# A change to a kernel

A Trainium2 kernel in raw Bass. Each change is traced through the code before it is run; then its result is given, and at the end why.

## The inputs

From the reference program:

~~~python
kernel_name = 'mk_decoder_preln_d2_seqx_r8_2b75ac'
~~~

The reference program's inputs, by name, type and shape:

~~~text
x: float32 [1, 1024, 128]
ctx_1024: float32 [1, 6404, 128]
L0_attn_Wq: float32 [128, 128]
L0_attn_bq: float32 [128]
L0_attn_Wk: float32 [128, 128]
L0_attn_bk: float32 [128]
L0_attn_Wv: float32 [128, 128]
L0_attn_bv: float32 [128]
L0_attn_Wfb: float32 [256, 128]
L0_attn_bfb: float32 [128]
L0_attn_Wo: float32 [128, 128]
L0_attn_bo: float32 [128]
L0_attn_g1: float32 [128]
L0_attn_b1: float32 [128]
L0_attn_g2: float32 [128]
L0_attn_b2: float32 [128]
L0_xattn_Wq: float32 [128, 128]
L0_xattn_bq: float32 [128]
L0_xattn_Wk: float32 [128, 128]
L0_xattn_bk: float32 [128]
L0_xattn_Wv: float32 [128, 128]
L0_xattn_bv: float32 [128]
L0_xattn_gamma: float32 [128]
L0_xattn_beta: float32 [128]
L0_ffn_w_freq_real: float32 [128, 128]
L0_ffn_w_freq_imag: float32 [128, 128]
L0_ffn_bias: float32 [128]
L1_attn_q_proj: float32 [128, 128]
L1_attn_k_proj: float32 [128, 128]
L1_attn_v_proj: float32 [128, 128]
L1_attn_o_proj: float32 [128, 128]
L1_xattn_W: float32 [128, 128]
L1_xattn_b: float32 [128]
L1_ffn_W1: float32 [8, 128, 512]
L1_ffn_b1: float32 [8, 512]
L1_ffn_W2: float32 [8, 512, 128]
L1_ffn_b2: float32 [8, 128]
L1_ffn_gate_W: float32 [128, 8]
L1_ffn_shared_W: float32 [128, 128]
L1_ffn_shared_b: float32 [128]
L1_ffn_gamma: float32 [128]
L1_ffn_beta: float32 [128]
~~~

## The kernel

This version passes the check below. Parts that the changes do not touch are left out, as marked.

~~~python
from contextlib import ExitStack
import concourse.bass as bass
from concourse import mybir
ALU = mybir.AluOpType
ACT = mybir.ActivationFunctionType
AX = mybir.AxisListType
F32 = mybir.dt.float32
F16 = mybir.dt.float16
BF16 = mybir.dt.bfloat16
P = 128
TOKENS = 1024
TT = TOKENS // P
HALF = 512
HT = HALF // P
# ... lines 15 to 19 left out
HPG = HEADS // GROUPS
STRIP = 32
EXPERTS, HIDDEN = 8, 512
HC = HIDDEN // P
# ... lines 24 to 26 left out
SQ = ["ident", "L0_attn_Wq", "L0_attn_Wk", "L0_attn_Wv", "blocks", "wfb_f", "wfb_r", "L0_attn_Wo", "L0_xattn_Wq",
      "xwk_t", "L0_xattn_Wv", "wr", "wi", "cos", "sin", "nsin", "wqc_t", "wkc_t", "wvc_t", "woc_t", "w1x_t",
      "L1_xattn_W", "L1_ffn_shared_W"]
COLS = ["L0_attn_bq", "L0_attn_bk", "L0_attn_bv", "L0_attn_g1", "L0_attn_b1", "L0_attn_g2", "L0_attn_b2",
        "L0_xattn_bq", "L0_xattn_bk", "L1_xattn_b"]
ROWS = ["L0_attn_bfb", "L0_attn_bo", "L0_xattn_bv", "L0_xattn_gamma", "L0_xattn_beta", "L0_ffn_bias",
        "L1_ffn_shared_b", "L1_ffn_gamma", "L1_ffn_beta"]
WSCALE = 64.0
def decoder_kernel(nc, a, out):
    with ExitStack() as ctx:
        def sb(name, shape, dt=F32):
            return ctx.enter_context(nc.sbuf_tensor(name, shape, dt))
        def sem(name):
            return ctx.enter_context(nc.semaphore(name))
        PS = ctx.enter_context(nc.psum_tensor("PS", [P, 8, HALF], F32))
        X = sb("X", [P, TT, P])
        XN = sb("XN", [P, TT, P])
        XT = sb("XT", [P, TOKENS])
        NAT = sb("NAT", [P, TT, P])
        BIG = sb("BIG", [P, (KT + 1) * HALF])
# ... lines 47 to 52 left out
        RM = sb("RM", [P, 2, HALF])
        LS = sb("LS", [P, 2, HALF])
# ... lines 55 to 66 left out
        SQUARES = sb("SQUARES", [P, len(SQ), P])
        W = {n: SQUARES[:, k, :] for k, n in enumerate(SQ)}
        COLUMNS = sb("COLUMNS", [P, len(COLS)])
        C = {n: COLUMNS[:, k:k + 1] for k, n in enumerate(COLS)}
        ROWS_ALL = sb("ROWS_ALL", [P, len(ROWS), P])
        R = {n: ROWS_ALL[:, k, :] for k, n in enumerate(ROWS)}
# ... lines 73 to 86 left out
        ident = W["ident"]
# ... lines 88 to 94 left out
        def norm_stage(src, dst, eps, scale=1.0, bias=0.0, turn=True, loaded=None, alongside=None):
# ... lines 96 to 124 left out
                def _(pool):
                    for h in range(2):
                        own = slice(h * HT, (h + 1) * HT)
                        pool.wait_ge(s_var, 2 * n + h + 1)
                        pool.tensor_tensor(RS[:, own], VE[:, own], NEGHALF[:, own], ALU.pow).then_inc(s_rstd, 1)
# ... lines 130 to 133 left out
                    def _(pe):
                        for t in range(TT):
                            pe.wait_ge(s_normed, n * TT + t + 1)
                            pe.transpose(PS[:, t // HT, (t % HT) * P:(t % HT + 1) * P], dst[:, t, :],
                                         ident[:, :]).then_inc(s_turned, 1)
                    @block.scalar
                    def _(act):
                        for h in range(2):
                            act.wait_ge(s_turned, turns * TT + (h + 1) * HT)
                            act.activation(XT[:, h * HALF:(h + 1) * HALF], PS[:, h, :], ACT.Identity,
                                           bias=bias, scale=scale).then_inc(s_xt, 1)
        CN = work(0, KT, P)
# ... lines 146 to 149 left out
            def _(sp):
                sp.dma_start(X[:, :, :], a["x"][0].rearrange("(t p) d -> p t d", p=P)).then_inc(s_x, 16)
                sp.dma_start(SQUARES[:, 0:EARLY, :], a["squares"][:, 0:EARLY, :]).then_inc(s_sq, 16)
                sp.dma_start(CN, ctx_main).then_inc(s_ctx, 16)
                sp.dma_start(VTAIL[:, :], ctx_tail).then_inc(s_ctx, 16)
                sp.dma_start(SQUARES[:, EARLY:, :], a["squares"][:, EARLY:, :]).then_inc(s_late, 16)
                sp.dma_start(BF_ALL[:, :, :], a["bf_squares"]).then_inc(s_mask, 16)
            @block.scalar
            def _(act):
                act.dma_start(COLUMNS[:, :], a["columns"]).then_inc(s_vec, 16)
                act.dma_start(ROWS_ALL[:, :, :].rearrange("p k d -> p (k d)"), a["rows"].partition_broadcast(P)
                              ).then_inc(s_vec, 16)
            @block.gpsimd
            def _(pool):
                pool.memset(NEGHALF[:, :], -0.5).then_inc(s_const, 1)
                pool.memset(ONES[:, :], 1.0).then_inc(s_const, 1)
# ... lines 166 to 185 left out
        with nc.Block() as block:
# ... lines 187 to 209 left out
            def _(pool):
                for v in (LQ, LK, LV):
                    pool.memset(v[:, 0:2], 0.0).then_inc(s_pad, 1)
                    pool.memset(v[:, PADW - 2:PADW], 0.0).then_inc(s_pad, 1)
            @block.scalar
            def _(act):
                for i, (v, b) in enumerate(((LQ, "L0_attn_bq"), (LK, "L0_attn_bk"), (LV, "L0_attn_bv"))):
                    for h in range(2):
                        act.wait_ge(s_lp, 2 * i + h + 1)
                        act.activation(v[:, 2 + h * HALF:2 + (h + 1) * HALF], PS[:, 2 * i + h, :], ACT.Identity,
                                       bias=C[b][:, 0:1]).then_inc(s_lq, 1)
                for n in range(9):
                    act.wait_ge(s_lsc, n + 1)
                    act.activation(PR[:, n // 3, (n % 3) * CW:(n % 3 + 1) * CW], PS[:, n % 6, 0:CW],
                                   ACT.Copy).then_inc(s_lev, 1)
                for j in range(3):
                    act.wait_ge(s_lch, 3 + j)
                    act.activation(PR[:, j, :], PR[:, j, :], ACT.Exp, scale=float(HD) ** -0.5).then_inc(s_lexp, 1)
            @block.vector
            def _(dve):
                dve.wait_ge(s_lq, 4)
                dve.wait_ge(s_pad, 4)
                for j in range(3):
                    dve.tensor_tensor(PR[:, j, :], LQ[:, 1:PADW - 1], LK[:, j:j + TOKENS + 2],
                                      ALU.mult).then_inc(s_prod, 1)
# ... lines 235 to 243 left out
                dve.tensor_tensor(LM, PR[:, 0, :], PR[:, 1, :], ALU.add).then_inc(s_lch, 1)
                dve.wait_ge(s_lch, 6)
                dve.tensor_tensor(LM, LM, PR[:, 2, :], ALU.add).then_inc(s_lch, 1)
# ... lines 247 to 250 left out
                for j in range(3):
                    dve.tensor_tensor(PR[:, j, :], PR[:, j, :], LV[:, j:j + TOKENS + 2], ALU.mult).then_inc(s_lch, 1)
                dve.wait_ge(s_lch, 10)
                dve.tensor_tensor(LA, PR[:, 0, :], PR[:, 1, :], ALU.add).then_inc(s_lch, 1)
                dve.wait_ge(s_lch, 12)
                dve.tensor_tensor(LA, LA, PR[:, 2, :], ALU.add).then_inc(s_lch, 1)
                dve.wait_ge(s_lch, 13)
                dve.tensor_tensor(LA, LA, LM, ALU.mult).then_inc(s_la, 1)
                for h in range(2):
                    dve.wait_ge(s_lz, (h + 1) * HT)
                    dve.tensor_tensor(NAT[:, h * HT:(h + 1) * HT, :],
                                      PS[:, h, :].rearrange("p (t d) -> p t d", d=P),
                                      R["L0_attn_bfb"][:, :].unsqueeze(1).broadcast_to([P, HT, P]),
                                      ALU.add).then_inc(s_lzc, 1)
        norm_stage(NAT, NAT, 1e-6, scale=C["L0_attn_g2"][:, 0:1], bias=C["L0_attn_b2"][:, 0:1], alongside=late_loads)
        lin = {"n": 0}
        s_lin, s_linb, s_ling, s_linx, s_lwait = (sem(n) for n in ("linear_done", "linear_biased", "linear_gelu", "linear_added", "linear_weights"))
        def linear_stage(weight, bias_row, gelu, meanwhile=None):
# ... lines 269 to 272 left out
            with nc.Block() as block:
# ... lines 274 to 276 left out
                def _(pe):
                    for t in range(TT):
                        pe.matmul(PS[:, t // HT, (t % HT) * P:(t % HT + 1) * P], XT[:, t * P:(t + 1) * P],
                                  weight, start=True, stop=True).then_inc(s_lin, 1)
                @block.vector
                def _(dve):
                    for h in range(2):
                        dve.wait_ge(s_lin, n * TT + (h + 1) * HT)
                        dve.tensor_tensor(NAT[:, h * HT:(h + 1) * HT, :],
                                          PS[:, h, :].rearrange("p (t d) -> p t d", d=P),
                                          bias_row.unsqueeze(1).broadcast_to([P, HT, P]),
                                          ALU.add).then_inc(s_linb, 1)
                    for h in range(2):
# ... lines 290 to 294 left out
                        dve.tensor_tensor(v, v, NAT[:, h * HT:(h + 1) * HT, :], ALU.add).then_inc(s_linx, 1)
                if gelu:
                    @block.scalar
                    def _(act):
                        for h in range(2):
                            act.wait_ge(s_linb, 2 * n + h + 1)
                            v = NAT[:, h * HT:(h + 1) * HT, :]
                            act.activation(v, v, ACT.Gelu).then_inc(s_ling, 1)
        linear_stage(W["L0_attn_Wo"][:, :], R["L0_attn_bo"][:, :], True)
        LOTS = (KT + 3) // 4
        with nc.Block() as block:
            @block.tensor
            def _(pe):
                pe.wait_ge(s_ctx, 32)
                for b in range(LOTS):
                    if b >= 4:
                        pe.wait_ge(s_ctx_lo, b - 3)
                    for t in range(4 * b, min(4 * b + 4, KT)):
                        mm = pe.transpose(PS[:, b % 4, (t % 4) * P:(t % 4 + 1) * P], CN[:, t, :], ident[:, :])
                    mm.then_inc(s_ctx_turned, 1)
                pe.transpose(PS[:, 4, 0:TAIL], VTAIL[:, :], ident[0:TAIL, 0:TAIL]).then_inc(s_ctx_turned, 1)
# ... lines 316 to 321 left out
            def _(act):
                for b in range(LOTS + 1):
                    src, cols = part(b)
                    act.wait_ge(s_ctx_turned, b + 1)
                    act.activation(CTH[:, cols], src, ACT.Copy).then_inc(s_ctx_hi, 1)
            @block.vector
            def _(dve):
                for b in range(LOTS + 1):
                    src, cols = part(b)
                    dve.wait_ge(s_ctx_hi, b + 1)
                    dve.tensor_tensor(CTL[:, cols], src, CTH[:, cols], ALU.subtract).then_inc(s_ctx_lo, 1)
        s_q, s_qs, s_qf, s_qh, s_ql, s_cb, s_cbs = (sem(n) for n in (
            "cross_q", "cross_q_biased", "cross_q_folded", "cross_q_high", "cross_q_low", "cross_key_bias", "cross_key_bias_kept"))
        s_sc, s_scc, s_mx, s_mxf, s_mt, s_mr, s_dg, s_mb = (sem(n) for n in (
            "cross_scores", "cross_scores_copied", "cross_max", "cross_max_joined", "cross_max_turned",
            "cross_max_rows", "cross_max_diagonal", "cross_max_spread"))
        s_sub, s_pr, s_pv, s_sv, s_sp, s_ot = (sem(n) for n in (
            "cross_shifted", "cross_probs", "cross_values", "cross_sum_vector", "cross_sum_pool", "cross_out_turned"))
        s_va, s_vb = sem("values_in_a"), sem("values_in_b")
        s_l, s_rl, s_on, s_of = sem("cross_sums"), sem("cross_sum_recip"), sem("cross_out"), sem("cross_finished")
        QF = work(KT * HALF - TOKENS, TOKENS)
        CB = sb("CB", [P, TT])
        xc = {"n": 0}
        def query_stage(w_query, query_bias, w_fold, key_bias):
            n = xc["n"]
            with nc.Block() as block:
                @block.tensor
                def _(pe):
                    for h in range(2):
                        pe.matmul(PS[:, h, :], w_query, XT[:, h * HALF:(h + 1) * HALF], start=True,
                                  stop=True).then_inc(s_q, 1)
                    for h in range(2):
                        pe.wait_ge(s_qs, 2 * n + h + 1)
                        pe.matmul(PS[:, 2 + h, :], w_fold, QF[:, h * HALF:(h + 1) * HALF], start=True,
                                  stop=True).then_inc(s_qf, 1)
                    for t in range(TT):
                        mm = pe.matmul(PS[:, 4, t:t + 1], QF[:, t * P:(t + 1) * P], key_bias, start=True, stop=True)
                    mm.then_inc(s_cb, 1)
                @block.scalar
                def _(act):
                    for h in range(2):
                        act.wait_ge(s_q, 2 * n + h + 1)
                        act.activation(QF[:, h * HALF:(h + 1) * HALF], PS[:, h, :], ACT.Identity,
                                       bias=query_bias).then_inc(s_qs, 1)
                    for h in range(2):
                        act.wait_ge(s_qf, 2 * n + h + 1)
                        act.activation(QH[:, h * HALF:(h + 1) * HALF], PS[:, 2 + h, :], ACT.Copy).then_inc(s_qh, 1)
                @block.vector
                def _(dve):
                    for h in range(2):
                        dve.wait_ge(s_qh, 2 * n + h + 1)
                        dve.tensor_tensor(QL[:, h * HALF:(h + 1) * HALF], PS[:, 2 + h, :],
                                          QH[:, h * HALF:(h + 1) * HALF], ALU.subtract).then_inc(s_ql, 1)
                    dve.wait_ge(s_cb, n + 1)
                    dve.tensor_copy(CB[:, :], PS[:, 4, 0:TT]).then_inc(s_cbs, 1)
# ... lines 377 to 383 left out
        def attend_stage(values_of, scores_of):
# ... lines 385 to 406 left out
            with nc.Block() as block:
# ... lines 408 to 423 left out
                def _(pe):
# ... lines 425 to 452 left out
                    if v is not None:
# ... lines 454 to 460 left out
                        for k in range(HT):
                            for e in summed:
                                mm = pe.matmul(PS[:, 7, v * HT + k:v * HT + k + 1], LS[:, e, k * P:(k + 1) * P],
                                               ONES[:, 0:1], start=(e == summed[0]), stop=(e == 1))
                        mm.then_inc(s_l, 1)
                    if s is not None:
# ... lines 467 to 470 left out
                        for k in range(HT):
                            mm = pe.transpose(PS[:, 7, k * P:(k + 1) * P], RM[:, 0, k * P:(k + 1) * P], ident[:, :])
                        mm.then_inc(s_mt, 1)
# ... lines 474 to 511 left out
                def _(dve):
# ... lines 513 to 515 left out
                    def add(i, u, first):
# ... lines 517 to 519 left out
                        if first and k == 0:
                            dve.tensor_copy(LS[:, 0, :], slot(j)).then_inc(s_sv, 1)
                        else:
                            dve.wait_ge(s_sv, dbase + i * len(dsums) + k)
                            dve.tensor_tensor(LS[:, 0, :], slot(j), LS[:, 0, :], ALU.add).then_inc(s_sv, 1)
                    def maximum(i, u, first):
# ... lines 526 to 528 left out
                        if first and u < 2:
# ... lines 530 to 533 left out
                    def part(i, u, first):
                        if v is not None:
                            shift(i, u)
                            if u - 2 in dsums:
                                add(i, u - 2, first)
                            if u == STEP - 1:
                                for w in dsums:
                                    if w + 2 >= STEP:
                                        add(i, w, first)
                        if s is not None and not (first and u < max_lag):
                            maximum(i, u - max_lag, first)
                    in_steps(dve, part)
                    if v is not None:
                        dve.tensor_tensor(tail_slot, tail_slot, PS[0:TAIL, 6, :], ALU.subtract).then_inc(s_sub, 1)
                    if s is not None:
# ... lines 549 to 555 left out
                    if v is not None:
                        dve.wait_ge(s_l, nv + 1)
                        dve.reciprocal(RL[:, v * HT:(v + 1) * HT], PS[:, 7, v * HT:(v + 1) * HT]).then_inc(s_rl, 1)
                        if s is None:
                            keep_mix(dve)
                    if s is not None:
                        dve.wait_ge(s_mt, ns + 1)
                        dve.tensor_reduce(MX[:, :], PS[:, 7, :].rearrange("p (k q) -> p k q", q=P), AX.X,
# ... lines 564 to 566 left out
                        dve.tensor_tensor(MC[:, :], MX[:, :], cb, ALU.add).then_inc(s_mr, 1)
# ... lines 568 to 570 left out
                        for k in range(HT):
                            dve.tensor_scalar(DG[:, k, :], ident[:, :], MX[:, k:k + 1], None,
                                              ALU.mult).then_inc(s_dg, 1)
                        if v is not None:
                            keep_mix(dve)
                if v is not None:
                    @block.gpsimd
                    def _(pool):
                        def part(i, u, first):
# ... lines 580 to 584 left out
                            if first and k == 0:
                                pool.tensor_copy(LS[:, 1, :], slot(j)).then_inc(s_sp, 1)
                            else:
                                pool.wait_ge(s_sp, pbase + i * len(psums) + k)
                                pool.tensor_tensor(LS[:, 1, :], slot(j), LS[:, 1, :], ALU.add).then_inc(s_sp, 1)
                        in_steps(pool, part)
                        pool.wait_ge(s_pr, vbase + TILES)
                        pool.wait_ge(s_sp, pbase + STEPS * len(psums))
                        l = LS[0:TAIL, 1, :]
                        pool.tensor_tensor(l, tail_slot, l, ALU.add).then_inc(s_sp, 1)
        def attend():
# ... lines 596 to 606 stand in the diff
                        pe.matmul(PS[:, t // HT, (t % HT) * P:(t % HT + 1) * P], OT[:, t * P:(t + 1) * P],
                                  w_value, start=True, stop=True).then_inc(s_on, 1)
                @block.vector
                def _(dve):
                    for t in range(TT):
                        dve.wait_ge(s_on, n * TT + (t // HT + 1) * HT)
                        dve.tensor_scalar(NAT[:, t, :], PS[:, t // HT, (t % HT) * P:(t % HT + 1) * P],
                                          RL[:, t:t + 1], None, ALU.mult).then_inc(s_of, 1)
            xc["n"] += 1
# ... lines 616 to 623 left out
        KS = work16(8192, PAIRS_ALL, TOKENS)
        VA = work(12288, TT, HEADS, STRIP)
# ... lines 626 to 629 left out
        AT = [AT3[:, g, :] for g in range(GROUPS - 1)] + [OT[:, :]]
# ... lines 631 to 637 left out
        s_cq0, s_ck1, s_cv0 = (sem(n) for n in ("causal_q_cleared", "causal_k_ones", "causal_v_set"))
# ... lines 639 to 647 left out
        norm_stage(X, XN, 1e-5)
        query_stage(W["L0_xattn_Wq"][:, :], C["L0_xattn_bq"][:, 0:1], W["xwk_t"][:, :], C["L0_xattn_bk"][:, 0:1])
        attend()
        mix_stage(W["L0_xattn_Wv"][:, :], ones_in_values)
        s_ew = sem("elementwise_chain")
        ew = {"n": 0}
        def elementwise_stage(ops):
            with nc.Block() as block:
                @block.vector
                def _(dve):
                    for o, i0, i1, op in ops:
                        if ew["n"]:
                            dve.wait_ge(s_ew, ew["n"])
                        dve.tensor_tensor(o, i0, i1, op).then_inc(s_ew, 1)
                        ew["n"] += 1
        def over_tokens(row):
            return row[:, :].unsqueeze(1).broadcast_to([P, TT, P])
        N3, X3, XN3 = NAT[:, :, :], X[:, :, :], XN[:, :, :]
        elementwise_stage([(N3, N3, over_tokens(R["L0_xattn_bv"]), ALU.add), (N3, N3, XN3, ALU.add)])
        norm_stage(NAT, NAT, 1e-5, turn=False)
        elementwise_stage([(N3, N3, over_tokens(R["L0_xattn_gamma"]), ALU.mult),
                           (N3, N3, over_tokens(R["L0_xattn_beta"]), ALU.add), (X3, X3, N3, ALU.add)])
        s_fa, s_fac, s_fm, s_fmc = (sem(n) for n in ("mix_parts", "mix_parts_copied", "mix_matrix", "mix_matrix_copied"))
        with nc.Block() as block:
            block.gpsimd(clear_queries)
            @block.tensor
            def _(pe):
                pe.matmul(PS[:, 0, 0:P], W["wr"][:, :], W["cos"][:, :], start=True, stop=False)
                pe.matmul(PS[:, 0, 0:P], W["wi"][:, :], W["sin"][:, :], start=False, stop=True).then_inc(s_fa, 1)
                pe.matmul(PS[:, 1, 0:P], W["wi"][:, :], W["cos"][:, :], start=True, stop=False)
                pe.matmul(PS[:, 1, 0:P], W["wr"][:, :], W["nsin"][:, :], start=False, stop=True).then_inc(s_fa, 1)
                pe.wait_ge(s_fac, 2)
                pe.matmul(PS[:, 2, 0:P], AMT[:, 0, :], W["cos"][:, :], start=True, stop=False)
                pe.matmul(PS[:, 2, 0:P], AMT[:, 1, :], W["nsin"][:, :], start=False, stop=True).then_inc(s_fm, 1)
            @block.scalar
            def _(act):
                for k in range(2):
                    act.wait_ge(s_fa, k + 1)
                    act.activation(AMT[:, k, :], PS[:, k, 0:P], ACT.Copy).then_inc(s_fac, 1)
                act.wait_ge(s_fm, 1)
                act.activation(MIX[:, :], PS[:, 2, 0:P], ACT.Copy, scale=1.0 / P).then_inc(s_fmc, 1)
        norm_stage(X, XN, 1e-5)
        linear_stage(MIX[:, :], R["L0_ffn_bias"][:, :], False, lambda pool: ones_in_keys(pool, 0))
        norm_stage(X, XN, 1e-5)
        s_cp, s_ch, s_cr1, s_cm, s_cl, s_cv, s_cst, s_cst2 = (sem(n) for n in (
            "causal_projected", "causal_high", "causal_rest", "causal_middle", "causal_low", "causal_values",
            "causal_stacked", "causal_keys_high_stacked"))
        with nc.Block() as block:
# ... lines 696 to 709 left out
            def _(pool):
                ones_in_keys(pool, 1)
                stack(pool, KS, KP, 1, (0, 2, 4), ((s_ch, 4),), s_cst2)
            @block.tensor
            def _(pe):
                for u in range(4):
                    w = W["wqc_t"] if u < 2 else W["wkc_t"]
                    pe.matmul(PS[:, u, :], w[:, :], XT[:, (u % 2) * HALF:(u % 2 + 1) * HALF], start=True,
                              stop=True).then_inc(s_cp, 1)
                for t in range(TT):
                    pe.matmul(PS[:, 4 + t // HT, (t % HT) * P:(t % HT + 1) * P], XT[:, t * P:(t + 1) * P],
                              W["wvc_t"][:, :], start=True, stop=True).then_inc(s_cp, 1)
# ... lines 722 to 725 left out
            def _(act):
                for u in range(4):
                    act.wait_ge(s_cp, u + 1)
                    act.activation(parts(u)[0], PS[:, u, :], ACT.Copy).then_inc(s_ch, 1)
                for u in range(4):
                    act.wait_ge(s_cr1, u + 1)
                    act.activation(parts(u)[1], RST[:, u % 2, :], ACT.Copy).then_inc(s_cm, 1)
                stack(act, KS, KP, 1, (1, 5, 3), ((s_ch, 4), (s_cm, 4), (s_cl, 4)), s_cst)
# ... lines 734 to 758 left out
            def _(sp):
                stack(sp, QS, QP, 0, (0, 1, 3, 2, 5, 4), ((s_ch, 2), (s_cm, 2), (s_cl, 2)), s_cst)
        s_c1, s_c1m, s_c1j, s_c1k, s_c1n, s_c1q = (sem(n) for n in (
            "causal_rows", "causal_rows_used", "causal_row_max_joined", "causal_max_rest", "causal_max_part",
            "causal_q_with_max"))
        s_c2, s_c2e, s_c2v, s_c2a = (sem(n) for n in ("causal_scores", "causal_probs", "causal_mixed", "causal_mix_kept"))
        SHORT_AT_END = 2
        LOT = ([(g, 0) for g in range(GROUPS - SHORT_AT_END)] + [(g, 1) for g in range(GROUPS)]
# ... lines 767 to 782 left out
        def columns(h, k):
            first = max(0, k * P - h * HALF)
# ... lines 785 to 814 left out
        with nc.Block() as block:
            @block.tensor
            def _(pe):
                def pass1(j):
# ... lines 819 to 821 left out
                    if item[0] == "turn":
                        pe.wait_ge(s_c1n, 3 * (item[1] + 1))
                        for t in range(HT):
                            mm = pe.matmul(PS[0:3 * HPG, b, t * P:(t + 1) * P],
                                           MXP[:, t, :, :].rearrange("p i k -> p (i k)"), IDB[:, :],
                                           start=True, stop=True)
                        mm.then_inc(s_c1, 1)
# ... lines 829 to 837 left out
                def scores(n, pair):
                    lot, k = STEPS2[n]
                    g, h = LOT[lot]
                    first, width = columns(h, k)
# ... lines 842 to 849 left out
                    for a in range(2):
                        mm = pe.matmul(PS[:, b + a, 0:width], KS[:, 2 * g + pair, k * P:(k + 1) * P],
                                       QS[:, g * HPG + 2 * pair + a, h * HALF + first:(h + 1) * HALF],
                                       start=not diagonal, stop=True, skip_group_check=True)
                    mm.then_inc(s_c2, 1)
                def values(n):
                    lot, k = STEPS2[n]
                    g, h = LOT[lot]
                    first, width = columns(h, k)
# ... lines 859 to 861 left out
                    for i in range(HPG):
                        mm = pe.matmul(PS[STRIP * i:STRIP * (i + 1), 6, first:HALF], VA[:, k, g * HPG + i, :],
                                       PB[:, n % 3, i, 0:width], start=(k == 0),
                                       stop=(k == (h + 1) * HT - 1), skip_group_check=True)
                    mm.then_inc(s_c2v, 1)
# ... lines 867 to 886 left out
            def _(act):
# ... lines 888 to 891 left out
                for n in range(N2):
                    lot, k = STEPS2[n]
                    first, width = columns(LOT[lot][1], k)
# ... lines 895 to 905 left out
            def _(dve):
# ... lines 907 to 912 left out
                for j, item in enumerate(ITEMS):
# ... lines 914 to 923 left out
                    dve.tensor_reduce(MXC[:, lot, t % HT, i:i + 1, c], PS[:, BANK[j], 0:row_width(t, c)], AX.X,
                                      ALU.max).then_inc(s_c1m, 1)
            @block.gpsimd
            def _(pool):
                for lot, (g, h) in enumerate(LOT):
# ... lines 929 to 935 left out
                    pool.tensor_scalar(MXN[:, :, :], maxima, -1.0, None, ALU.mult).then_inc(s_c1k, 1)
# ... lines 937 to 951 left out
            def _(sp):
                for lot, (g, h) in enumerate(LOT):
                    sp.wait_ge(s_c1m, ITEMS.index(("turn", lot)) + 1)
                    if lot >= 1:
                        sp.wait_ge(s_c1q, 16 * HPG * lot)
                    for i in range(HPG):
                        row = HROWS * (i % 2) + MAXROW
                        sp.dma_start(QS[row:row + 3, g * HPG + i, h * HALF:(h + 1) * HALF],
                                     MP[3 * i:3 * (i + 1), :]).then_inc(s_c1q, 16)
        s_ct1, s_cr, s_ca, s_ct2, s_ca2, s_co, s_cx = (sem(n) for n in (
# ... lines 962 to 966 left out
        with nc.Block() as block:
            @block.tensor
            def _(pe):
                for t in range(TT):
                    if t >= 4:
                        pe.wait_ge(s_ca, t - 3)
                    for g in range(GROUPS):
                        mm = pe.transpose(PS[:, t % 4, g * P:(g + 1) * P], AT[g][:, t * P:(t + 1) * P], ident[:, :])
                    mm.then_inc(s_ct1, 1)
                for t in range(TT):
                    pe.wait_ge(s_ca, t + 1)
                    pe.transpose(PS[:, 4 + t // HT, (t % HT) * P:(t % HT + 1) * P], AN[:, t, :],
                                 ident[:, :]).then_inc(s_ct2, 1)
                for t in range(TT):
                    pe.wait_ge(s_ca2, t // HT + 1)
                    pe.matmul(PS[:, 6 + t // HT, (t % HT) * P:(t % HT + 1) * P], ANT[:, t * P:(t + 1) * P],
                              W["woc_t"][:, :], start=True, stop=True).then_inc(s_co, 1)
            @block.scalar
            def _(act):
                for h in range(2):
                    act.wait_ge(s_ct2, (h + 1) * HT)
                    act.activation(ANT[:, h * HALF:(h + 1) * HALF], PS[:, 4 + h, :], ACT.Copy).then_inc(s_ca2, 1)
            @block.vector
            def _(dve):
                for t in range(TT):
                    src = PS[:, t % 4, :].rearrange("p (h s) -> p h s", s=STRIP)
                    dve.wait_ge(s_ct1, t + 1)
                    dve.reciprocal(RN[:, t, :], src[:, :, HD]).then_inc(s_cr, 1)
                    dve.wait_ge(s_cr, t + 1)
                    dve.tensor_tensor(AN[:, t, :].rearrange("p (h d) -> p h d", d=HD), src[:, :, 0:HD],
                                      RN[:, t, :].unsqueeze(2).broadcast_to([P, HEADS, HD]),
                                      ALU.mult).then_inc(s_ca, 1)
                for h in range(2):
# ... lines 1000 to 1011 stand in the diff
        B1 = work(7168, EXPERTS * HC)
        B1S = work(7208, 2, HC)
        B2 = work(7232, P)
        GW = work(7360, EXPERTS)
        LG = work(7424, TT, EXPERTS)
        G1 = work(7488, TT, EXPERTS, EXPERTS)
        G2 = work(8000, TT, EXPERTS, EXPERTS)
        LOW = work(8512, EXPERTS, EXPERTS)
        RK = work(8576, TT, EXPERTS)
        S8 = work(8640, TT)
        CMB = work(8704, TT, EXPERTS)
        CMT = work(8768, TOKENS)
# ... lines 1024 to 1028 left out
        s_wa, s_wb, s_ws, s_wh, s_wl, s_xh, s_xl = (sem(n) for n in (
# ... lines 1030 to 1032 left out
        def load_expert(sp, e, k):
            s = s_wa if k == 0 else s_wb
            sp.dma_start(RAW[:, k, 0, :], a["L1_ffn_W1"][bass.ds(e, 1), :, :].rearrange("e d h -> d (e h)")
                         ).then_inc(s, 16)
            sp.dma_start(RAW[:, k, 1, :].rearrange("p (c d) -> p c d", d=P),
                         a["L1_ffn_W2"][bass.ds(e, 1), :, :].rearrange("e (c p) d -> p (e c) d", p=P)
                         ).then_inc(s, 16)
        def split_expert(pool, i, k):
            e = i * 2 + k
            def by(k):
                return FACTORS[:, k:k + 1].unsqueeze(2).broadcast_to([P, 2, HIDDEN])
            raw, high, low = RAW[:, k, :, :], WH[:, k, :, :], WL[:, k, :, :]
            pool.wait_ge(s_wa if k == 0 else s_wb, 32 * i + 32)
            pool.tensor_tensor(raw, raw, by(1), ALU.mult).then_inc(s_ws, 1)
            pool.wait_ge(s_ws, e + 1)
# ... lines 1048 to 1074 stand in the diff
                for t in range(TT):
                    mm = pe.matmul(PS[:, 0, t * EXPERTS:(t + 1) * EXPERTS], XT[:, t * P:(t + 1) * P], GW,
                                   start=True, stop=True)
                mm.then_inc(s_gl, 1)
                for t in range(TT):
# ... lines 1080 to 1095 stand in the diff
                def chained(instruction):
                    instruction.then_inc(s_gc, 1)
                    steps[0] += 1
                def across(v):
                    return v.unsqueeze(2).broadcast_to([P, TT, EXPERTS])
                for h in range(2):
                    half = slice(h * HALF, (h + 1) * HALF)
                    dve.wait_ge(s_xh, h + 1)
                    dve.tensor_tensor(XL[:, half], XT[:, half], XH[:, half], ALU.subtract).then_inc(s_xl, 1)
                dve.wait_ge(s_gl, 1)
                dve.tensor_reduce(S8, PS[:, 0, 0:TT * EXPERTS].rearrange("p (t e) -> p t e", e=EXPERTS), AX.X,
                                  ALU.max).then_inc(s_gc, 1)
# ... lines 1108 to 1113 stand in the diff
                dve.reciprocal(S8, S8).then_inc(s_gc, 1)
                dve.wait_ge(s_gc, 4)
                dve.tensor_tensor(LG, LG, across(S8), ALU.mult).then_inc(s_gc, 1)
                dve.wait_ge(s_gc, 5)
                mine = LG.unsqueeze(3).broadcast_to([P, TT, EXPERTS, EXPERTS])
                other = LG.unsqueeze(2).broadcast_to([P, TT, EXPERTS, EXPERTS])
                dve.tensor_tensor(G1, other, mine, ALU.is_gt).then_inc(s_gc, 1)
                dve.tensor_tensor(G2, other, mine, ALU.is_equal).then_inc(s_gc, 1)
                dve.wait_ge(s_gc, 7)
                dve.wait_ge(s_gw, 48)
                dve.tensor_tensor(G2, G2, LOW.unsqueeze(1).broadcast_to([P, TT, EXPERTS, EXPERTS]),
                                  ALU.mult).then_inc(s_gc, 1)
                dve.wait_ge(s_gc, 8)
                dve.tensor_tensor(G1, G1, G2, ALU.add).then_inc(s_gc, 1)
                dve.wait_ge(s_gc, 9)
                dve.tensor_reduce(RK, G1, AX.X, ALU.add).then_inc(s_gc, 1)
                dve.wait_ge(s_gc, 10)
                dve.scalar_tensor_tensor(out=CMB, in0=RK, scalar=1.5, in1=LG, op0=ALU.is_lt,
                                         op1=ALU.mult).then_inc(s_gc, 1)
                dve.wait_ge(s_gc, 11)
                dve.tensor_reduce(S8, CMB, AX.X, ALU.add).then_inc(s_gc, 1)
                dve.wait_ge(s_gc, 12)
# ... lines 1136 to 1156 stand in the diff
                    half = slice(h * HALF, (h + 1) * HALF)
# ... lines 1158 to 1167 stand in the diff
            @block.sync
            def _(sp):
                with sp.Fori(1, PAIRS) as i:
                    for k in range(2):
                        sp.wait_ge(s_wl, i * 2 + k - 1)
# ... lines 1173 to 1178 stand in the diff
                        split_expert(pool, i, k)
            @block.tensor
            def _(pe):
                def product(o, high, low, rhs_high, rhs_low, start, stop):
                    pe.matmul(o, high, rhs_high, start=start, stop=False)
                    pe.matmul(o, high, rhs_low, start=False, stop=False)
                    return pe.matmul(o, low, rhs_high, start=False, stop=stop)
                def hidden(i, k, first):
                    slot, h = k // 2, k % 2
# ... lines 1188 to 1190 left out
                    for c in range(HC):
                        if not (first and k == 0):
                            pe.wait_ge(s_hh, (i * UPP + k - 1) * HC + c + 1)
                        cols = slice(c * P, (c + 1) * P)
                        product(PS[:, c, :], WH[:, slot, 0, cols], WL[:, slot, 0, cols], XH[:, half], XL[:, half],
                                True, True).then_inc(s_h, 1)
                def output(i, k, early):
                    slot, h = k // 2, k % 2
                    pe.wait_ge(s_hl, (i * UPP + k + 1) * HC)
                    if not early:
                        pe.wait_ge(s_acc, (i * UPP + k - 1) * HT)
                    for t in range(HT):
                        for c in range(HC):
                            cols, mine = slice(c * P, (c + 1) * P), slice(t * P, (t + 1) * P)
# ... lines 1205 to 1213 stand in the diff
                            output(i - 1, UPP - 1, False)
                step(0, True)
                with pe.Fori(1, PAIRS) as i:
                    step(i, False)
                output(PAIRS - 1, UPP - 1, False)
            @block.scalar
            def _(act):
                def step(i, first):
                    for k in range(UPP):
                        slot, h = k // 2, k % 2
                        if h == 0:
                            act.activation(B1S[:, slot, :], B1[:, bass.ds(i * (2 * HC) + slot * HC, HC)],
                                           ACT.Copy).then_inc(s_bc, 1)
                            act.wait_ge(s_bc, i * 2 + slot + 1)
                        if not (first and k < 2):
                            act.wait_ge(s_y, (i * UPP + k - 1) * HT)
                        for c in range(HC):
                            act.wait_ge(s_h, (i * UPP + k) * HC + c + 1)
                            bias = B1S[:, slot, c:c + 1]
                            act.activation(HID[:, h, c, :], PS[:, c, :], ACT.Gelu, bias=bias,
                                           scale=1.0 / WSCALE).then_inc(s_hg, 1)
                            act.activation(HH[:, h, c, :], PS[:, c, :], ACT.Gelu, bias=bias,
                                           scale=1.0 / WSCALE).then_inc(s_hh, 1)
                step(0, True)
                with act.Fori(1, PAIRS) as i:
# ... lines 1239 to 1244 stand in the diff
                        dve.wait_ge(s_hh, (i * UPP + k) * HC + c + 1)
                        dve.tensor_tensor(HL[:, h, c, :], HID[:, h, c, :], HH[:, h, c, :],
                                          ALU.subtract).then_inc(s_hl, 1)
                def accumulate(i, k):
                    slot, h = k // 2, k % 2
                    dve.wait_ge(s_y, (i * UPP + k + 1) * HT)
                    for t in range(HT):
                        v = ACC[:, h * HT + t, :]
                        dve.scalar_tensor_tensor(out=v, in0=PS[:, 4 + k % 2, t * P:(t + 1) * P],
                                                 scalar=CMB[:, h * HT + t, bass.ds(i * 2 + slot, 1)], in1=v,
                                                 op0=ALU.mult, op1=ALU.add).then_inc(s_acc, 1)
# ... lines 1256 to 1265 stand in the diff
                accumulate(PAIRS - 1, UPP - 1)
        norm_stage(ACC, NAT, 1e-5, turn=False)
        elementwise_stage([(N3, N3, over_tokens(R["L1_ffn_gamma"]), ALU.mult),
                           (N3, N3, over_tokens(R["L1_ffn_beta"]), ALU.add), (X3, X3, N3, ALU.add)])
        with nc.Block() as block:
            @block.sync
            def _(sp):
                sp.dma_start(out[0].rearrange("(t p) d -> p t d", p=P), X[:, :, :]).then_inc(s_out, 16)
                sp.wait_ge(s_out, 16)
def kernel(**inputs):
# ... lines 1276 to 1282 left out
    f["w1x_t"] = f["L1_xattn_W"].T
# ... lines 1284 to 1287 left out
    f["b1_cols"] = f["L1_ffn_b1"].reshape(EXPERTS * HC, P).T
    k = np.arange(P)
    turn = 2.0 * np.pi * (np.outer(k, k) % P) / P
    f["ident"] = np.eye(P, dtype=np.float32)
# ... lines 1292 to 1302 left out
    e = np.arange(EXPERTS)
    f["lower"] = (e[None, :] < e[:, None]).astype(np.float32).reshape(-1)
    used = ("x", "ctx_1024", "squares", "bf_squares", "columns", "rows", "lower", "b1_cols", "L1_ffn_b2", "L1_ffn_gate_W",
# ... lines 1306 to 1316 left out
~~~

## The check

Each version is built for the chip and then run in the instruction-level simulator with its race detector on. The run must end, and the outputs must be finite and agree with the reference within bounds. A version can fail by a data race, a semaphore race, a deadlock, NaN or inf, wrong values, a read of memory that it has not written, or a refusal by the build. The simulator fills memory that was never written with NaN and refuses most reads of bytes that still belong to an earlier tile. The race detector takes semaphore waits and drains, with what follows from them, as order. Queue order serves between TensorE's matmuls and transposes, except in the row-tile case below; on another engine it does not order a compute instruction's write after an earlier compute instruction's read, whatever the distance. It also counts as data races, when nothing orders them, two engines on one PSUM bank and 32-partition quadrant, reads included; two matmuls from different row tiles of one tiling mode into one bank and quadrant; and two Pool instructions in which different Q7 cores both read or both write the same 16 partitions, the cores being counted from each operand's start partition. A wait on an engine's compute instruction covers its earlier compute instructions. Most reads of SBUF or PSUM bytes last written under another tensor's name are refused, padding included.

## Change 1, to the kernel above

~~~diff
--- before.py
+++ after.py
@@ -596,11 +596,13 @@
             attend_stage(None, 0)
             attend_stage(0, 1)
             attend_stage(1, None)
-        def mix_stage(w_value, meanwhile=None):
+        def mix_stage(w_value, meanwhile=None, loads=None):
             n = xc["n"]
             with nc.Block() as block:
                 if meanwhile is not None:
                     block.gpsimd(meanwhile)
+                if loads is not None:
+                    block.sync(loads)
                 @block.tensor
                 def _(pe):
                     for t in range(TT):
@@ -1000,12 +1002,6 @@
                     dve.wait_ge(s_co, (h + 1) * HT)
                     v = X[:, h * HT:(h + 1) * HT, :]
                     dve.tensor_tensor(v, PS[:, 6 + h, :].rearrange("p (t d) -> p t d", d=P), v, ALU.add).then_inc(s_cx, 1)
-        norm_stage(X, XN, 1e-5)
-        query_stage(W["w1x_t"][:, :], C["L1_xattn_b"][:, 0:1], W["L1_xattn_W"][:, :], C["L1_xattn_b"][:, 0:1])
-        attend()
-        mix_stage(ident[:, :])
-        elementwise_stage([(X3, X3, N3, ALU.add)])
-        norm_stage(X, XN, 1e-5)
         ACC = work(0, TT, P)
         HID = work(1024, 2, HC, HALF)
         RAW = work(5120, 2, 2, HIDDEN)
@@ -1048,27 +1044,29 @@
             pool.tensor_tensor(high, raw, by(0), ALU.mult).then_inc(s_wh, 1)
             pool.wait_ge(s_wh, e + 1)
             pool.tensor_tensor(low, raw, high, ALU.subtract).then_inc(s_wl, 1)
-        s_fs, s_gw, s_b1, s_gl, s_gc, s_ge, s_ct, s_ctc, s_sg, s_b2 = (sem(n) for n in (
-            "factors_set", "gate_loaded", "hidden_biases_loaded", "gate_logits", "gate_chain", "gate_exp", "combine_turned", "combine_kept",
+        s_fs, s_sb, s_gw, s_b1, s_gl, s_gc, s_ge, s_ct, s_ctc, s_sg, s_b2 = (sem(n) for n in (
+            "factors_set", "shared_biased", "gate_loaded", "hidden_biases_loaded", "gate_logits", "gate_chain", "gate_exp", "combine_turned", "combine_kept",
             "shared_gelu", "bias_mixed"))
+        def load_gate_and_first(sp):
+            sp.dma_start(GW, a["L1_ffn_gate_W"]).then_inc(s_gw, 16)
+            sp.dma_start(LOW.rearrange("p a b -> p (a b)"), a["lower"].partition_broadcast(P)).then_inc(s_gw, 16)
+            sp.dma_start(B2[0:EXPERTS, :], a["L1_ffn_b2"]).then_inc(s_gw, 16)
+            load_expert(sp, 0, 0)
+            sp.dma_start(B1, a["b1_cols"]).then_inc(s_b1, 16)
+            load_expert(sp, 1, 1)
+        norm_stage(X, XN, 1e-5)
+        query_stage(W["w1x_t"][:, :], C["L1_xattn_b"][:, 0:1], W["L1_xattn_W"][:, :], C["L1_xattn_b"][:, 0:1])
+        attend()
+        mix_stage(ident[:, :], loads=load_gate_and_first)
+        elementwise_stage([(X3, X3, N3, ALU.add)])
+        norm_stage(X, XN, 1e-5)
         with nc.Block() as block:
-            @block.sync
-            def _(sp):
-                sp.dma_start(B2[0:EXPERTS, :], a["L1_ffn_b2"]).then_inc(s_gw, 16)
-                sp.dma_start(GW, a["L1_ffn_gate_W"]).then_inc(s_gw, 16)
-                sp.dma_start(LOW.rearrange("p a b -> p (a b)"), a["lower"].partition_broadcast(P)).then_inc(s_gw, 16)
-                load_expert(sp, 0, 0)
-                load_expert(sp, 1, 1)
-                sp.dma_start(B1, a["b1_cols"]).then_inc(s_b1, 16)
-                sp.wait_ge(s_gw, 48)
-                sp.wait_ge(s_b1, 16)
             @block.gpsimd
             def _(pool):
                 pool.memset(FACTORS[:, 0:1], 1.0).then_inc(s_fs, 1)
                 pool.memset(FACTORS[:, 1:2], WSCALE).then_inc(s_fs, 1)
                 pool.wait_ge(s_fs, 2)
                 split_expert(pool, 0, 0)
-                split_expert(pool, 0, 1)
             @block.tensor
             def _(pe):
                 pe.wait_ge(s_gw, 48)
@@ -1080,16 +1078,6 @@
                     mm = pe.matmul(PS[:, 1 + t // HT, (t % HT) * P:(t % HT + 1) * P], XT[:, t * P:(t + 1) * P],
                                    W["L1_ffn_shared_W"][:, :], start=True, stop=True)
                 mm.then_inc(s_gl, 1)
-                pe.wait_ge(s_gc, 14)
-                for t in range(TT):
-                    mm = pe.transpose(PS[0:EXPERTS, 3 + t // HT, (t % HT) * P:(t % HT + 1) * P], CMB[:, t, :],
-                                      ident[:, :])
-                mm.then_inc(s_ct, 1)
-                pe.wait_ge(s_ctc, 1)
-                for t in range(TT):
-                    mm = pe.matmul(PS[:, 5 + t // HT, (t % HT) * P:(t % HT + 1) * P],
-                                   CMT[0:EXPERTS, t * P:(t + 1) * P], B2[0:EXPERTS, :], start=True, stop=True)
-                mm.then_inc(s_b2, 1)
             @block.vector
             def _(dve):
                 steps = [0]
@@ -1108,6 +1096,11 @@
                 dve.wait_ge(s_gc, 1)
                 dve.tensor_tensor(LG, PS[:, 0, 0:TT * EXPERTS].rearrange("p (t e) -> p t e", e=EXPERTS),
                                   across(S8), ALU.subtract).then_inc(s_gc, 1)
+                dve.wait_ge(s_gl, 2)
+                dve.tensor_tensor(NAT[:, :, :].rearrange("p (h t) d -> p h t d", h=2),
+                                  PS[:, 1:3, :].rearrange("p h (t d) -> p h t d", d=P),
+                                  R["L1_ffn_shared_b"][:, :].unsqueeze(1).unsqueeze(1).broadcast_to([P, 2, HT, P]),
+                                  ALU.add).then_inc(s_sb, 1)
                 dve.wait_ge(s_ge, 1)
                 dve.tensor_reduce(S8, LG, AX.X, ALU.add).then_inc(s_gc, 1)
                 dve.wait_ge(s_gc, 3)
@@ -1136,21 +1129,6 @@
                 dve.reciprocal(S8, S8).then_inc(s_gc, 1)
                 dve.wait_ge(s_gc, 13)
                 dve.tensor_tensor(CMB, CMB, across(S8), ALU.mult).then_inc(s_gc, 1)
-                dve.wait_ge(s_ct, 1)
-                dve.tensor_copy(CMT[0:EXPERTS, :].rearrange("p (h q) -> p h q", h=2),
-                                PS[0:EXPERTS, 3:5, :]).then_inc(s_ctc, 1)
-                dve.tensor_scalar(CMB, CMB, 1.0 / WSCALE, None, ALU.mult).then_inc(s_ctc, 1)
-                dve.wait_ge(s_gl, 2)
-                dve.tensor_tensor(NAT[:, :, :].rearrange("p (h t) d -> p h t d", h=2),
-                                  PS[:, 1:3, :].rearrange("p h (t d) -> p h t d", d=P),
-                                  R["L1_ffn_shared_b"][:, :].unsqueeze(1).unsqueeze(1).broadcast_to([P, 2, HT, P]),
-                                  ALU.add).then_inc(s_gc, 1)
-                dve.wait_ge(s_sg, 1)
-                dve.wait_ge(s_b2, 1)
-                dve.scalar_tensor_tensor(out=ACC.rearrange("p t d -> p (t d)").rearrange("p (h q) -> p h q", h=2),
-                                         in0=NAT[:, :, :].rearrange("p t d -> p (t d)").rearrange(
-                                             "p (h q) -> p h q", h=2),
-                                         scalar=0.5, in1=PS[:, 5:7, :], op0=ALU.mult, op1=ALU.add).then_inc(s_gc, 1)
             @block.scalar
             def _(act):
                 for h in range(2):
@@ -1158,10 +1136,10 @@
                     act.activation(XH[:, half], XT[:, half], ACT.Copy).then_inc(s_xh, 1)
                 act.wait_ge(s_gc, 2)
                 act.activation(LG, LG, ACT.Exp).then_inc(s_ge, 1)
-                act.wait_ge(s_gc, 15)
+                act.wait_ge(s_sb, 1)
                 act.activation(NAT[:, :, :], NAT[:, :, :], ACT.Gelu).then_inc(s_sg, 1)
-        s_bc, s_h, s_hg, s_hh, s_hl, s_y, s_acc = (sem(n) for n in (
-            "expert_biases_set", "expert_hidden", "expert_gelu", "expert_gelu_high", "expert_gelu_low", "expert_out", "expert_added"))
+        s_ai, s_bc, s_h, s_hg, s_hh, s_hl, s_y, s_acc = (sem(n) for n in (
+            "accumulator_started", "expert_biases_set", "expert_hidden", "expert_gelu", "expert_gelu_high", "expert_gelu_low", "expert_out", "expert_added"))
         PAIRS = EXPERTS // 2
         UPP = 4
         with nc.Block() as block:
@@ -1173,6 +1151,7 @@
                         load_expert(sp, i * 2 + k, k)
             @block.gpsimd
             def _(pool):
+                split_expert(pool, 0, 1)
                 with pool.Fori(1, PAIRS) as i:
                     for k in range(2):
                         pool.wait_ge(s_y, HT * (UPP * (i - 1) + 2 * k + 2))
@@ -1205,9 +1184,21 @@
                             mm = product(PS[:, 4 + k % 2, mine], HH[:, h, c, mine], HL[:, h, c, mine],
                                          WH[:, slot, 1, cols], WL[:, slot, 1, cols], c == 0, c == HC - 1)
                         mm.then_inc(s_y, 1)
+                def mix_biases():
+                    for t in range(TT):
+                        mm = pe.transpose(PS[0:EXPERTS, 4 + t // HT, (t % HT) * P:(t % HT + 1) * P], CMB[:, t, :],
+                                          ident[:, :])
+                    mm.then_inc(s_ct, 1)
+                    pe.wait_ge(s_ctc, 1)
+                    for t in range(TT):
+                        mm = pe.matmul(PS[:, 6 + t // HT, (t % HT) * P:(t % HT + 1) * P],
+                                       CMT[0:EXPERTS, t * P:(t + 1) * P], B2[0:EXPERTS, :], start=True, stop=True)
+                    mm.then_inc(s_b2, 1)
                 def step(i, first):
                     for k in range(UPP):
                         hidden(i, k, first)
+                        if first and k == 0:
+                            mix_biases()
                         if k > 0:
                             output(i, k - 1, first and k - 1 < 2)
                         elif not first:
@@ -1239,6 +1230,13 @@
                     step(i, False)
             @block.vector
             def _(dve):
+                def start_accumulator():
+                    dve.wait_ge(s_sg, 1)
+                    dve.wait_ge(s_b2, 1)
+                    dve.scalar_tensor_tensor(out=ACC.rearrange("p t d -> p (t d)").rearrange("p (h q) -> p h q", h=2),
+                                             in0=NAT[:, :, :].rearrange("p t d -> p (t d)").rearrange(
+                                                 "p (h q) -> p h q", h=2),
+                                             scalar=0.5, in1=PS[:, 6:8, :], op0=ALU.mult, op1=ALU.add).then_inc(s_ai, 1)
                 def low(i, k):
                     h = k % 2
                     for c in range(HC):
@@ -1256,10 +1254,16 @@
                 def step(i, first):
                     for k in range(UPP):
                         low(i, k)
+                        if first and k == 0:
+                            start_accumulator()
                         if k > 0:
                             accumulate(i, k - 1)
                         elif not first:
                             accumulate(i - 1, UPP - 1)
+                dve.wait_ge(s_ct, 1)
+                dve.tensor_copy(CMT[0:EXPERTS, :].rearrange("p (h q) -> p h q", h=2),
+                                PS[0:EXPERTS, 4:6, :]).then_inc(s_ctc, 1)
+                dve.tensor_scalar(CMB, CMB, 1.0 / WSCALE, None, ALU.mult).then_inc(s_ctc, 1)
                 step(0, True)
                 with dve.Fori(1, PAIRS) as i:
                     step(i, False)
~~~

### Trace

1. The hunks, in order.
- `mix_stage` gains `loads`, run on `block.sync`.
- The L1 cross-attention calls move below the `work` views and `load_expert`.
- New semaphores `s_sb` and `s_ai`. `load_gate_and_first` issues GW, LOW, B2, expert 0, B1 and expert 1 on SP.
- The gate block loses its SP body, with `sp.wait_ge(s_gw, 48)` and `sp.wait_ge(s_b1, 16)`. It also loses `split_expert(pool, 0, 1)` and the combine and bias work in banks 3 to 6.
- The shared-bias add into NAT moves earlier and signals `s_sb`, which ACT now waits on.
- The expert block gains `split_expert(pool, 0, 1)`, `mix_biases` (banks 4 to 7), `start_accumulator`, and the CMT copy and CMB scaling.

2. Do the early loads overwrite live bytes of BIG? RAW covers columns 5120 to 7167, B1 7168 to 7199, B2 from 7232, GW 7360 to 7367 and LOW 8512 to 8575. They are issued in the `mix_stage` block, after the last `attend_stage` block. The printed body of that block reads OT, `w_value` and RL, and writes NAT and bank 0 or 1. OT and RL are declared in omitted lines, so their placement is not visible. No printed line puts them in BIG. QF, which lies in BIG, is last read in `query_stage` and is finished with by then. Nothing printed fails here.

3. Which waits protect the loaded operands in the gate block? GW, LOW and B2 share `s_gw`, 16 each, 48 in all. PE has `pe.wait_ge(s_gw, 48)` before the gate matmuls. DVE has `dve.wait_ge(s_gw, 48)` before LOW is used. B2 is read by PE in the later block, after PE's own wait. `split_expert(pool, 0, 0)` waits `s_wa` at 32, the full count for two DMAs. These are covered.

4. Is the moved NAT add ordered? DVE waits `s_gl` at 2, the increment after the eight shared matmuls into banks 1 and 2. It then writes NAT and increments `s_sb`. ACT waits `s_sb` at 1 before Gelu, and `s_sg` follows. The `s_gc` count loses only trailing increments: LG subtract 2, the sum 3, and so on to the final CMB multiply at 14. The remaining waits, 3 to 13, still match their producers. This closes.

5. Is B1 loaded before its first read? The DMA is `sp.dma_start(B1, a["b1_cols"]).then_inc(s_b1, 16)`. The only printed wait on `s_b1` was `sp.wait_ge(s_b1, 16)`, and the diff deletes it. The reader is ACT in the expert block, at `i = 0, k = 0`: `act.activation(B1S[:, slot, :], B1[:, bass.ds(i * (2 * HC) + slot * HC, HC)], ACT.Copy)`. It is the first statement of the step for `h == 0`, with no wait before it. ACT's body is printed from `def step` through `step(0, True)`.

6. Could another wait order B1 by implication? Expert 0's pair on `s_wa` is issued before B1, so pool's wait in the gate block says nothing of it. `s_gw` is also earlier. Expert 1's pair on `s_wb` is issued after B1, but its wait now lies in pool's `split_expert(pool, 0, 1)` inside the expert block, and ACT's B1 read waits for nothing in that block. The Trainium skill's DMA page says that completion is not FIFO per issuing engine and that only the full count shows the data landed.

7. Could block boundaries close it? The boundary may order the engines, but a DMA's transfer ends apart from its issuing sequencer. The kernel itself waits for the transfers of its initial load block inside later blocks, for instance `pe.wait_ge(s_ctx, 32)`. The final block likewise waits `s_out` explicitly. Nothing printed makes a block's end a DMA completion. The DMA write to columns 7168 to 7199 and ACT's read of 7168 to 7171 therefore have no ordering edge.

8. Are the new PSUM uses ordered? `mix_biases` transposes into banks 4 and 5, partitions 0 to 7, and increments `s_ct`. DVE copies those banks after `s_ct` and increments `s_ctc`, and PE waits for it before going on. Output for `k = 0` rewrites bank 4 only later in the PE queue. Banks 6 and 7 receive the bias product, then DVE reads them after `s_b2`. Banks 0 to 3 hold hidden results that ACT reads, so there is no shared bank. CMB scaling writes after `s_ct`, hence after the transposes read CMB.

9. Is CMB scaling visible to `accumulate(0, 0)`? DVE scales CMB, then `low(0, 0)` increments `s_hl` to 4. PE's output waits `s_hl` at 4 and produces `s_y = 4`, which DVE waits for. The wait covers the earlier scaling, so this closes.

10. Is ACC ordered in the same way? The DVE sequence is `low(0, 0)`, `start_accumulator`, `accumulate(0, 0)`. The start writes ACC and increments `s_ai`, yet no printed line waits on `s_ai`. `accumulate(0, 0)` waits only `s_y >= 4`. PE's output for `k = 0` needs `s_hl >= 4`, already reached before `start_accumulator`, and `early` is true, so `s_acc` is skipped. `hidden(0, 1)` waits `s_hh`, from ACT. No chain passes through the ACC write. The accumulate then reads and rewrites `ACC[:, 0, :]` after an unwaited DVE write. The Trainium skill's vector page warns that the pipeline drain does not make a same-engine read-after-write safe. This is a second unordered pair.

11. Weighing: the expert 1 split precedes pool's loop and `s_wl` still reaches its counts, so no deadlock appears. The B1 load against ACT's first bias copy is unordered on every schedule and is met first in the expert block. The ACC pair follows. The race detector is expected to report a data race.

Verdict before the run: it fails with a data race (chance of passing: 4 in 100).

### Result

The version failed with a data race.

~~~text
RaceCondition: Single-core race (core 0)
READ(BIG) without proper synchronization with prior op WRITE(BIG) that updates hidden_biases_loaded to 16, but this READ only waited on hidden_biases_loaded >= 0. The prior op is SDMA packets on HWDGE queue of SP (qSPDynamicHW) engines 0,1,2,3,4,5,6,7,8,9,10,11,12,13,14,15 (#95 on engine 0).
Prior Instruction I-8312 :  SP DMACopy out=[dt.float32@BIG_set+7168:[[26112, 128], [1, 32]]] in=[dt.float32@in_b1_cols_set:[[32, 128], [1, 32]]] queue=qSPDynamicHW mode=Copy oob_is_err=True cce_op=AluOpType.bypass single_packet=False ant_dge_precooked=True  update:S[hidden_biases_loaded]+=16
Current Instruction I-9255 : ACT Activation out=[dt.float32@BIG_set+7208:[[26112, 128], [1, 4]]] in=[dt.float32@BIG_set+7168:[[26112, 128], [1, 4]], 0, 1, 0] func=ActivationFunctionType.Copy  update:S[expert_biases_set]++1
~~~

## Trying a fix

Steps 5 to 7 found it: prior I-8312 is the B1 load, adding 16 to `hidden_biases_loaded` (`s_b1`); current I-9255 is ACT's first B1S copy, which waited for 0. ACT needs the full count. Step 10's unwaited `s_ai` is mended too.

~~~diff
--- before.py
+++ after.py
@@ -1226,4 +1226,5 @@
                             act.activation(HH[:, h, c, :], PS[:, c, :], ACT.Gelu, bias=bias,
                                            scale=1.0 / WSCALE).then_inc(s_hh, 1)
+                act.wait_ge(s_b1, 16)
                 step(0, True)
                 with act.Fori(1, PAIRS) as i:
@@ -1238,4 +1239,5 @@
                                                  "p (h q) -> p h q", h=2),
                                              scalar=0.5, in1=PS[:, 6:8, :], op0=ALU.mult, op1=ALU.add).then_inc(s_ai, 1)
+                    dve.wait_ge(s_ai, 1)
                 def low(i, k):
                     h = k % 2
~~~

ACT's wait for 16 on `s_b1` covers every B1 read, and DVE's wait on `s_ai` puts the ACC start before both early accumulates. Each semaphore has one producer and reaches its count, so no deadlock is added. The left-out waits of `hidden` on the second expert's split, which now runs in this block, are the main remaining risk; they likely use `s_wl` per slot. Chance of passing: 88 in 100.

The patched version passed the check.

The pass confirms that the reported B1 pair is ordered. It tests both waits together, so the `s_ai` hunk is not proven alone, and the patched version was not run on a chip. The patch cures the fault and keeps the change. DVE now holds `low(0, 1)` until the ACC write is done; a wait just before `accumulate(0, 0)` would also order the pair, without holding `low(0, 1)`. The forecast guesses at the left-out waits of `hidden`.

## Why change 1 failed

The rule that decides the case comes from the Trainium skill's DMA page: only the full completion count shows that the data has landed. Before the change, `sp.wait_ge(s_b1, 16)` in the gate block protected the copy, one block ahead of the reader.

On a chip, a late transfer would let ACT copy stale biases, although the long stretch of work between may often hide it (not run).

The trace in hindsight. The verdict before the run was right. Step 5 decided it, and steps 6 and 7 ruled out the other waits and the block boundary. Step 10 gives the DVE sequence wrongly: `low(0, 1)` runs between `start_accumulator` and `accumulate(0, 0)`. Its conclusion stands on the printed code, because PE's output for `k = 0` waits only for `s_hl` at 4, which `low(0, 0)` supplies. It also rests on lines 1188 to 1190 of `hidden`, which are left out, holding no wait that follows the ACC write. `accumulate(0, 1)` was already covered: its `s_y` at 8 rests on `s_hl` at 8, from `low(0, 1)`, which follows the ACC write. Step 2 rests on left-out lines for where OT and RL live and for what the omitted part of `attend_stage` reads. No run reported the ACC pair, and the patched version orders it with `dve.wait_ge(s_ai, 1)`. It has no separate wait for the CMB scaling, which step 9 found covered.

To carry over. When a DMA load is moved into an earlier block and the old block's waits are deleted, list each deleted wait, and for every buffer it covered find a wait for that DMA's full count ahead of the first reader.
